# A change to a kernel

A Trainium2 kernel in Tile for eight cores. Each change is traced through the code before it is run; then its result is given, and at the end why.

## The inputs

From the reference program:

~~~python
kernel_name = 'mk_recurrent_d2_jaxref_r4_f5de78'
~~~

The reference program's inputs, by name, type and shape, before any split over the cores:

~~~text
L0_attn_x: bfloat16 [8, 512, 256]
L0_attn_w_qkv: bfloat16 [768, 256]
L0_attn_w_swiglu: bfloat16 [512, 256]
L0_attn_w_out: bfloat16 [256, 256]
L0_ffn_router_w1: bfloat16 [256, 128]
L0_ffn_router_w2: bfloat16 [128, 16]
L0_ffn_w1: bfloat16 [16, 256, 512]
L0_ffn_w2: bfloat16 [16, 256, 512]
L0_ffn_w3: bfloat16 [16, 512, 256]
L1_attn_ln_scale: bfloat16 [256]
L1_attn_ln_bias: bfloat16 [256]
L1_attn_wq: bfloat16 [256, 256]
L1_attn_wk: bfloat16 [256, 256]
L1_attn_wv: bfloat16 [256, 256]
L1_ffn_Wr: bfloat16 [256, 8]
L1_ffn_rb: bfloat16 [8]
L1_ffn_W1: bfloat16 [8, 256, 512]
L1_ffn_W2: bfloat16 [8, 512, 256]
L1_ffn_W3: bfloat16 [8, 256, 512]
L1_ffn_Ws1: bfloat16 [256, 512]
L1_ffn_Ws2: bfloat16 [512, 256]
L1_ffn_Ws3: bfloat16 [256, 512]
~~~

## The kernel

This version passes the check below. Parts that the changes do not touch are left out, as marked.

~~~python
import contextlib
import concourse.bass as bass
import concourse.tile as tile
from concourse import mybir
from concourse.libnrt import PhysicalAddress, logical_to_physical_core_id
from concourse.masks import make_identity
from concourse.replica_groups import get_dma_mask_from_physical
BF = mybir.dt.bfloat16
F32 = mybir.dt.float32
I32 = mybir.dt.int32
A = mybir.AluOpType
AF = mybir.ActivationFunctionType
AX = mybir.AxisListType
P = 128
# ... lines 15 to 25 left out
def kernel(tc, ins, outs):
    nc = tc.nc
    V, S, T, G, SP = nc.vector, nc.scalar, nc.tensor, nc.gpsimd, nc.sync
    out = outs[0]
    ins = {k: v[:] for k, v in ins.items()}
    with tc.sbuf_pool(name="const", bufs=1) as cp, tc.sbuf_pool(name="work", bufs=1) as wp, tc.sbuf_pool(name="we", bufs=8) as wep:
# ... lines 32 to 52 left out
        def load_pair(s1_, s2_, s3_):
            ts = []
            for nm, s_, pat in (("w1s", s1_, 0), ("w2s", s2_, 0), ("w3s", s3_, 1)):
                n = s_.shape[0]
                t_ = wep.tile([P, 2, 1024], BF, name=nm, tag=nm)
                if pat == 0:
                    v_ = t_[:, 0:n].rearrange("p e (k f) -> p e k f", k=2)
                else:
                    v_ = t_[:, 0:n].rearrange("p e (k f) -> p e k f", k=4)
                SP.dma_start(out=v_, in_=s_.rearrange("e (k p) f -> p e k f", p=P))
                ts.append(v_)
            return ts
        for q in range(8):
            e = slice(2 * q, 2 * q + 2)
            ew.append(load_pair(ins["L0_ffn_w1"][e], ins["L0_ffn_w2"][e], ins["L0_ffn_w3"][e]))
# ... lines 68 to 77 left out
        G.tensor_copy(lnTf[:], lnT[:])
# ... lines 79 to 88 left out
        ident = cp.tile([P, P], BF, name="ident")
        make_identity(nc, ident[:])
# ... lines 91 to 93 left out
        G.affine_select(
# ... lines 95 to 97 left out
        G.iota(iota1[:, 0, :], pattern=[[1, 64]], base=1, channel_multiplier=0, allow_small_or_imprecise_dtypes=True)
# ... lines 99 to 104 left out
        V.tensor_reduce(hmask[:], ident[:].rearrange("p (h d) -> p h d", d=16), AX.X, A.add)
        emask = cp.tile([P, 2], F32, name="emask")
        V.tensor_reduce(emask[:], hmask[:].rearrange("p (j t) -> p t j", t=2), AX.X, A.add)
        rev7 = cp.tile([1, 8], F32, name="rev7")
        G.iota(rev7[:], pattern=[[-1, 8]], base=7, channel_multiplier=0, allow_small_or_imprecise_dtypes=True)
# ... lines 110 to 112 left out
        def rsq(o, i):
            G.tensor_tensor(out=o, in0=i, in1=mhalf[:, 0 : i.shape[-1]], op=A.pow)
# ... lines 115 to 123 left out
        ) as rp:
# ... lines 125 to 127 left out
            with tc.manual_schedule(engines={mybir.EngineType.Activation, mybir.EngineType.PE}):
# ... lines 129 to 131 left out
                V.tensor_scalar(vv[:, 0:4], mv[:, :, 1], 1e-5, None, A.add)
                V.tensor_scalar(vv[:, 4:8], mv[:, :, 1], 1.0 + EPS, EPS * 1e-5, A.mult, A.add)
# ... lines 134 to 144 left out
                for k in range(2):
                    t = PS([P, 6, 128], BF)
                    for j in range(6):
                        T.transpose(t[:, j], wq_r[:, j, k * 128 : k * 128 + 128], ident[:])
                    S.copy(wqT[:, k], t[:].rearrange("p j c -> p (j c)"))
                xnT = W([P, 2, 512], BF, "xnT")
                t = PS([P, 2, 4, 128], BF)
                for i in range(4):
                    for k in range(2):
                        T.transpose(t[:, k, i], xn[:, i, k * 128 : k * 128 + 128], ident[:])
                V.tensor_copy(xnT[:].rearrange("p k c -> p (k c)"), t[:].rearrange("p k i c -> p (k i c)"))
                t = PS([P, 2, 4, 128], BF)
                for k in range(2):
                    for j in range(4):
                        T.transpose(t[:, k, j], wsg_r[:, j, k * 128 : k * 128 + 128], ident[:])
# ... lines 160 to 167 left out
                V.scalar_tensor_tensor(hs[:], hth[:], 1.0, hp[:], A.add, A.mult)
                lg = PS([64, 256])
                def logits():
                    t = PS([P, 2, 2, 128], BF)
                    for k in range(2):
                        for j in range(2):
                            T.transpose(t[:, k, j], wo_r[:, j, k * 128 : k * 128 + 128], ident[:])
# ... lines 175 to 188 left out
                G.tensor_scalar(ncc[:, :, 0], cc[:], -1.0, None, A.mult)
                G.tensor_copy(ncc[:, :, 1], cc[:])
                G.tensor_tensor(c2[:], ncc[:], ncc[:], A.mult)
                G.tensor_scalar(c2[:], c2[:], 1.0 / 256, None, A.mult)
                junk = W([P, 256], BF, "junk")
                qks = []
                for ii in range(2):
                    vps = PS([P, 2, 256])
                    s2 = slice(2 * ii, 2 * ii + 2)
                    for h in range(2):
                        i = 2 * ii + h
                        qk = PS([P, 2, 256])
                        qks.append(qk)
# ... lines 202 to 221 left out
                    for h in range(2):
                        i = 2 * ii + h
                        S.activation(vs[:, i], vps[:, h], AF.Copy, scale=cc[:, i : i + 1])
                    G.tensor_tensor(ssq[:, s2], ssq[:, s2], c2[:, s2], A.mult)
                    S.activation(lsq[:, s2], ssq[:, s2], AF.Ln, bias=cst[:, 1:2])
                    S.activation(rqk[:, s2], lsq[:, s2], AF.Exp, scale=-0.5)
                    G.tensor_tensor(rqk[:, s2], rqk[:, s2], ncc[:, s2], A.mult)
                cs = []
                for i in range(4):
                    S.activation(wkv[:, i, 0:256], qks[i][:, 1], AF.Exp, scale=rqk[:, i, 1:2])
                    G.tensor_tensor(wkv[:, i, 256:512], vs[:, i], wkv[:, i, 0:256], A.mult)
                    S.activation(eq[:, i], qks[i][:, 0], AF.Exp, scale=rqk[:, i, 0:1])
                def cumsum(i):
                    c = PS([P, 2, 256])
                    cs.append(c)
# ... lines 237 to 269 left out
                def denom(i):
                    den = rp.tile([P, 256], F32, name="den", tag="den", bufs=4)
                    S.activation(den[:], cs[i][:, 0], AF.Ln, bias=cst[:, 0:1])
                    kvs = rp.tile([P, 256], BF, name="kvs", tag="kvs", bufs=4)
                    S.copy(kvs[:], cs[i][:, 1])
                    G.tensor_tensor(den[:], den[:], lnq[:, i], A.add)
                    dens.append((den, kvs))
                def gated(i):
                    den, kvs = dens[i]
                    y1 = rp.tile([P, 256], BF, name="y1", tag="y1")
                    S.activation(y1[:], den[:], AF.Exp, scale=-1.0)
                    G.tensor_tensor(yy[:, i], kvs[:], y1[:], A.mult)
# ... lines 282 to 286 left out
                for j in range(2):
                    T.transpose(tmp_[:, j], mk[:, j * 128 : j * 128 + 128], ident[0:64, 0:64])
# ... lines 289 to 323 left out
                V.scalar_tensor_tensor(sm[:, 3:4], zz[:, 0:1], 1e-9, zz[:, 1:2], A.mult, A.add)
                V.tensor_copy(sm[0:32, 4:5], sm[32:64, 3:4])
                V.tensor_tensor(sm[0:32, 5:6], sm[0:32, 3:4], sm[0:32, 4:5], A.add)
# ... lines 327 to 332 left out
                def GA(hf):
                    for k in range(2):
# ... lines 335 to 345 left out
                        else:
                            S.copy(xeT[:, k, hf * 512 : hf * 512 + 512], g[:])
                ST = W([P, 8, 4, 128], BF, "ST")
                def STH(hf):
                    ts = [PS([P, 2, 4, 128], BF) for _ in range(2)]
                    for i in range(4):
                        for q in range(4):
                            T.transpose(
                                ts[q // 2][:, q % 2, i],
                                Sel[:, i, 8 * hf + 2 * q : 8 * hf + 2 * q + 2].rearrange("p e j -> p (e j)"),
                                ident[:],
# ... lines 357 to 376 left out
                def GU(q):
# ... lines 378 to 380 left out
                    for dst, ws in ((g, w1s), (u, w2s)):
                        for eo in range(2):
                            e = 2 * q + eo
                            for fb in range(4):
                                for k in range(2):
                                    T.matmul(
                                        dst[:, eo, fb],
# ... lines 388 to 392 left out
                    sg = rp.tile([P, 2, 4, 64], BF, name="sg0", tag="sg0")
                    S.activation(sg[:], g[:], AF.Silu)
                    hh = rp.tile([P, 2, 4, 64], BF, name="hh0", tag="hh0")
# ... lines 396 to 423 left out
                for j in range(2):
                    T.transpose(tmp2[:, j], wg[:, j * 128 : j * 128 + 128], ident[0:64, 0:64])
# ... lines 426 to 432 left out
                for i in range(4):
                    for k in range(2):
                        T.transpose(t[:, k, i], yy[:, i, k * 128 : k * 128 + 128], ident[:])
                S.copy(yT[:].rearrange("p k c -> p (k c)"), t[:].rearrange("p k i c -> p (k i c)"))
# ... lines 437 to 439 left out
                for fb in range(2):
# ... lines 441 to 446 left out
                    th = rp.tile([P, 512], BF, name="th5", tag="th5")
                    S.activation(th[:], g[:], AF.Silu)
                    V.tensor_tensor(zT[:, fb], th[:], u[:], A.mult)
                cmb = [PS([P, 2, 256]) for _ in range(2)]
# ... lines 451 to 459 left out
                for ii in range(2):
                    o = PS([P, 2, 256])
                    for h in range(2):
                        i = 2 * ii + h
                        for k in range(2):
                            T.matmul(o[:, h], zT[:, k, i * 128 : i * 128 + 128], woT[:, k], start=k == 0, stop=k == 1)
                    V.tensor_tensor(s0[:, 2 * ii : 2 * ii + 2], o[:], xn[:, 2 * ii : 2 * ii + 2], A.add)
# ... lines 467 to 474 left out
                x1 = wp.tile([P, 4, 256], F32, name="x1")
                sx = wp.tile([P, 4], F32, name="sx")
                sq = wp.tile([P, 4], F32, name="sq")
                for ii in range(2):
                    th = rp.tile([P, 2, 256], BF, name="th6", tag="th6")
                    S.activation(th[:], cmb[ii][:], AF.Silu)
                    b = rp.tile([P, 2, 256], BF, name="b6", tag="b6")
                    V.tensor_tensor(b[:], th[:], s0[:, 2 * ii : 2 * ii + 2], A.mult)
                    for h in range(2):
                        i = 2 * ii + h
                        V.scalar_tensor_tensor(
                            x1[:, i], b[:, h], 1.0, xt[:, i], A.mult, A.add, accum_out=sx[:, i : i + 1]
                        )
                S.preload_act_table_set("natural_log_exp_and_others")
                for i in range(3):
                    S.activation(junk[:], x1[:, i], AF.Square, accum_out=sq[:, i : i + 1])
                junk3 = W([P, 256], BF, "junk3")
                V.scalar_tensor_tensor(
                    junk3[:], x1[:, 3], 1.0, x1[:, 3], A.mult, A.mult, accum_out=sq[:, 3:4]
# ... lines 494 to 496 left out
        ) as rp, contextlib.ExitStack() as es:
            cur_pool[0] = wp1
            every = [wep.tile([P, 2, 1024], BF, name=nm, tag=nm) for nm in ("w1s", "w2s") * 2]
            again = [wep.tile([P, 2, 1024], BF, name="w3s", tag="w3s") for _ in range(4)]
            alert = W([P, 8], I32, "alert")
            G.memset(alert[:], 0)
# ... lines 503 to 511 left out
            xn2 = W([P, 4, 256], BF, "xn2")
# ... lines 513 to 515 left out
            va = W([P, 4, 16, 32], BF, "va")
            qm = W([P, 2, 2, 512], BF, "qm")
# ... lines 518 to 520 left out
            att = W([P, 4, 256], BF, "att")
            flgi = W([1, 32], I32, "flgi")
            G.memset(va[:], 1.0)
            with tc.psum_pool(name="psc", bufs=2) as pc, tc.psum_pool(name="psf", bufs=4) as pf:
                def PF(shape, dt=F32):
                    return pf.tile(shape, dt, name="pf", tag="pf")
                def expert(wts, chunks, fac, silu=False, late=0):
                    hT = rp.tile([P, 4, 512], BF, name="hT1", tag="hT1")
                    gs = {}
                    def gate(fb):
                        g = PF([P, 512])
                        for k in range(2):
                            T.matmul(g[:], wts[1][:, k, fb * 128 : fb * 128 + 128], x1T[:, k], start=k == 0, stop=k == 1)
                        th = rp.tile([P, 512], BF, name="th7", tag="th5")
                        if silu:
                            S.activation(th[:], g[:], AF.Silu)
                            a = th
                        else:
                            S.activation(th[:], g[:], AF.Tanh, scale=0.5)
                            if fb < late:
                                a = (th, g)
                            else:
                                a = rp.tile([P, 512], BF, name="a7", tag="a5")
                                V.scalar_tensor_tensor(a[:], th[:], 1.0, g[:], A.add, A.mult)
                        gs[fb] = a
                    def up(fb):
                        u = PF([P, 512])
                        for k in range(2):
                            T.matmul(u[:], wts[0][:, k, fb * 128 : fb * 128 + 128], x1T[:, k], start=k == 0, stop=k == 1)
                        if isinstance(gs[fb], tuple):
                            th, g = gs[fb]
                            gu = rp.tile([P, 512], BF, name="gu", tag="a5")
                            V.tensor_tensor(gu[:], g[:], u[:], A.mult)
                            G.scalar_tensor_tensor(hT[:, fb], th[:], 1.0, gu[:], A.add, A.mult)
                        else:
                            V.tensor_tensor(hT[:, fb], gs[fb][:], u[:], A.mult)
                    def down(i):
                        y = PF([P, 256])
# ... lines 559 to 562 left out
                        else:
                            V.scalar_tensor_tensor(yacc[:, i], y[:], fac(i), yacc[:, i], A.mult, A.add)
                    for fb in range(4):
                        chunks.append((0.53, lambda fb=fb: gate(fb)))
                        chunks.append((0.53, lambda fb=fb: up(fb)))
                    for i in range(4):
                        chunks.append((0.53, lambda i=i: down(i)))
                def max_attention():
                    with tc.For_i(0, 16, 1) as hh:
                        qh = rp.tile([16, 2, 512], BF, name="qh", tag="qh", bufs=1)
                        for a in range(2):
                            ps = PF([16, 512])
# ... lines 575 to 578 left out
                            V.tensor_copy(qh[:, a], ps[:])
                        for i in range(4):
                            ps = PF([P, 512])
                            T.matmul(ps[:], qh[:, 0, i * 128 : i * 128 + 128], qh[:, 1], start=True, stop=True)
                            nm = rp.tile([P, 4], F32, name="nm", tag="nm", bufs=1)
                            V.tensor_reduce(nm[:, 0:1], ps[:], AX.X, A.max)
                            V.tensor_scalar(nm[:, 1:2], nm[:, 0:1], -1.0 / 16, None, A.mult)
                            pr = rp.tile([P, 512], BF, name="pr", tag="pr", bufs=1)
# ... lines 587 to 590 left out
                            t = PF([P, 4, 128], BF)
                            for kt in range(4):
                                T.transpose(t[:, kt], pr[:, kt * 128 : kt * 128 + 128], ident[:])
                            pt = rp.tile([P, 4, 128], BF, name="pt", tag="pt", bufs=1)
                            V.tensor_copy(pt[:], t[:])
                            o = PF([P, 16])
                            for kt in range(4):
                                T.matmul(
                                    o[:],
                                    pt[:, kt],
                                    va[:, kt, bass.ds(hh, 1), 0:16].rearrange("p h d -> p (h d)"),
                                    start=kt == 0,
                                    stop=kt == 3,
                                )
                            V.tensor_scalar(att[:, i, bass.ds(hh * 16, 16)], o[:], nm[:, 3:4], None, A.mult)
# ... lines 606 to 612 left out
                V.tensor_scalar(vv1[:, 0:4], var1[:], 1e-5, None, A.add)
                V.tensor_scalar(vv1[:, 4:8], var1[:], 1.0 + 1e-6, 1e-11, A.mult, A.add)
                rr1 = W([P, 8], F32, "rr1")
                lr1 = W([P, 8], F32, "lr1")
                with tc.manual_schedule(engines={mybir.EngineType.Activation, mybir.EngineType.PE}):
# ... lines 618 to 621 left out
                    for i in range(4):
                        if i < 3:
                            V.tensor_scalar(
                                zn[:, i], x1[:, i], mean1[:, i : i + 1], rr1[:, 4 + i : 5 + i], A.subtract, A.mult
                            )
                        else:
                            S.activation(
                                zn[:, i], x1[:, i], AF.Identity, bias=nb[:, i : i + 1], scale=rr1[:, 4 + i : 5 + i]
                            )
                    for h in range(2):
                        tz = [PF([P, 2, 128], BF) for _ in range(2)]
                        for a in range(2):
                            for k in range(2):
                                T.transpose(tz[k][:, a], zn[:, 2 * h + a, k * 128 : k * 128 + 128], ident[:])
                        V.tensor_scalar(
# ... lines 637 to 641 left out
                            A.add,
# ... lines 643 to 651 left out
                    V.tensor_scalar(xn1[:, 3], x1[:, 3], mean1[:, 3:4], rr1[:, 3:4], A.subtract, A.mult)
                    def proj(g):
                        if g:
                            pk, pq = PF([P, 512]), PF([P, 512])
                            for ps, a in ((pk, 1), (pq, 0)):
                                for k in range(2):
                                    T.matmul(
                                        ps[:], wqk[:, a, k, g * 128 : g * 128 + 128], x2T[:, k], start=k == 0, stop=k == 1
                                    )
                            V.tensor_copy(kT[:, g], pk[:])
                            for a in range(2):
                                V.tensor_scalar(qm[:, g, a], pq[:], emask[:, a : a + 1], None, A.mult)
                            return
                        hs_ = [slice(0, 256), slice(256, 512)]
                        pks, pqs = [], []
                        for h in hs_:
                            pqs.append(PF([P, 256]))
                            pks.append(PF([P, 256]))
                            for ps, a in ((pqs[-1], 0), (pks[-1], 1)):
                                for k in range(2):
                                    T.matmul(ps[:], wqk[:, a, k, 0:128], x2T[:, k, h], start=k == 0, stop=k == 1)
                            V.tensor_scalar(qm[:, 0, 0, h], pqs[-1][:], emask[:, 0:1], None, A.mult)
                            if h.start == 0:
                                V.tensor_copy(kT[:, 0, h], pks[0][:])
                        V.tensor_copy(kT[:, 0, hs_[1]], pks[1][:])
                        for h, pq in zip(hs_, pqs):
                            V.tensor_scalar(qm[:, 0, 1, h], pq[:], emask[:, 1:2], None, A.mult)
                    proj(0)
# ... lines 680 to 695 stand in the diff
                            )
                        for a in range(2):
                            S.activation(pts[g, kt][:, 2 * a : 2 * a + 2], sc[a][:], AF.Exp, scale=1.0 / 16)
                    def pv(g):
                        oT = PF([P, 2, 256])
                        for par in range(2):
                            for kt in range(4):
# ... lines 703 to 718 stand in the diff
                            lambda: V.reciprocal(rd[:], t[:, :, :, 16:17]),
                            lambda: V.tensor_tensor(
                                att[:, q, cl].rearrange("p (h a d) -> p a h d", a=2, d=16),
                                t[:, :, :, 0:16],
# ... lines 723 to 729 stand in the diff
                        V.tensor_copy(os_[:], oT[:])
                        t = PF([P, 2, 2, 4, 32], BF)
                        for i in range(2):
                            for par in range(2):
                                T.transpose(
                                    t[:, i, par].rearrange("p h d -> p (h d)"),
                                    os_[:, par, i * 128 : i * 128 + 128],
# ... lines 737 to 791 stand in the diff
                                stages[0][n]()
                            if n:
                                stages[1][n - 1]()
                    def final_all():
                        fixed = W([P, 4, 256], BF, "fixed")
                        for ii in range(2):
                            sl = slice(2 * ii, 2 * ii + 2)
                            th = rp.tile([P, 2, 256], BF, name="th8", tag="th6")
                            S.activation(th[:], yacc[:, sl], AF.Silu, scale=2.0)
                            V.tensor_tensor(s1[:, sl], att[:, sl], xn2[:, sl], A.add)
                            b = rp.tile([P, 2, 256], BF, name="b8", tag="b6")
                            V.tensor_tensor(b[:], th[:], s1[:, sl], A.mult)
                            V.tensor_tensor(fixed[:, sl], b[:], x1[:, sl], A.add)
                        return fixed
                    LIMIT = 8 * 64 + 7
                    pieces = [(0, 256), (256, 128), (384, 128), (0, 512)]
                    def sem(r, p):
                        return cc_.sems[12 + r - 1 if p == 3 else 4 * p + r // 2]
                    def slot(r, p):
                        if p == 3:
                            return again[r // 2][:, r % 2]
                        t0, n = pieces[p]
                        return every[r // 2][:, r % 2, 2 * t0 : 2 * t0 + 2 * n]
                    def store(eng, r, p, ap):
                        t0, n = pieces[p]
                        eng.dma_start(
# ... lines 818 to 826 left out
                    def send(arm, r, p, src, dst=None):
                        phys = lambda k: logical_to_physical_core_id(arm.logical - r + k, arm.node_id_4)
                        pa = PhysicalAddress.from_phys(phys(0), node_id=arm.node_id_4)
                        cc_.remote_dma(
                            slot(r, p) if dst is None else dst,
# ... lines 832 to 847 left out
                    def send_first():
                        cc_.wait_entry_barrier(synchronizes=[e[:] for e in every + again] + [alert[:]])
                        half0 = mines[0][:, 0:2].rearrange("p i d -> p (i d)")
# ... lines 851 to 868 left out
                    steps = [(g, kt) for g in range(4) for kt in range(4)]
                    step(*steps[0])
                    def vproj(ii):
                        ps = PF([P, 2, 16, 16])
                        for h in range(2):
                            i = 2 * ii + h
# ... lines 875 to 882 left out
                        V.tensor_copy(va[:, 2 * ii : 2 * ii + 2, :, 0:16], ps[:])
                    tx = [PF([P, 4, 128], BF) for _ in range(2)]
                    for i in range(4):
                        for k in range(2):
                            T.transpose(tx[k][:, i], xn1[:, i, k * 128 : k * 128 + 128], ident[:])
# ... lines 888 to 891 left out
                    lp = PF([P, 4, 8])
# ... lines 893 to 898 left out
                    V.tensor_tensor(sel[:], raw[:], rbb[:].unsqueeze(1).to_broadcast([P, 4, 8]), A.add)
# ... lines 900 to 907 left out
                    def extremes():
                        tt = lambda o, a, b, op: G.tensor_tensor(o, a, b, op)
                        for a in range(2):
# ... lines 911 to 913 left out
                            else:
                                tt(y[:], qm[:, :, 0], qm[:, :, 1], A.add)
                                tt(x[:], y[:], y[:], A.mult)
                            for n in (256, 128):
                                tt(y[:, :, 0:n], x[:, :, 0:n], x[:, :, n : 2 * n], A.add)
                                tt(x[:, :, 0:n], y[:, :, 0:n], y[:, :, 0:n], A.mult)
                            tt(x[:, :, 0:64], x[:, :, 0:64], x[:, :, 64:128], A.add)
                            tt(fin[:, 2 * a : 2 * a + 2], x[:, :, 0:32], x[:, :, 32:64], A.add)
                        for n in (16, 8, 4, 2, 1):
                            tt(fin[:, :, 0:n], fin[:, :, 0:n], fin[:, :, n : 2 * n], A.add)
                        tt(pw[:], fin[:, :, 0], mhalf[:, 12:16], A.pow)
                        tt(pw[:, 2:4], pw[:, 0:2], pw[:, 2:4], A.mult)
                    def guard():
                        qkm = pw[:, 2:4]
                        bnd = PF([1, 2, 8])
# ... lines 929 to 933 left out
                        V.tensor_scalar(bm[:, 1:2], bm[:, 0:1], 1.0, None, A.add)
# ... lines 935 to 943 left out
                    G.memset(warn[:], 0)
# ... lines 945 to 949 left out
                    SlT = W([P, 4, 128], BF, "SlT")
# ... lines 951 to 960 left out
                    def slots():
# ... lines 962 to 969 left out
                        G.tensor_tensor(Slw[:], Sl[:], wsel[:, :, 2:4].unsqueeze(3).to_broadcast([P, 4, 2, 64]), A.mult)
                    def gather():
                        g = PF([P, 2, 128])
# ... lines 973 to 982 left out
                    def slot_weights():
                        t = PF([P, 4, 128], BF)
                        for i in range(4):
                            T.transpose(t[:, i], Slw[:, i].rearrange("p a c -> p (a c)"), ident[:])
                        V.tensor_copy(SlT[:], t[:])
                    C = {}
                    def cup(which):
                        u = PF([P, 4, 2, 64])
                        for a in range(2):
                            for fb in range(4):
                                for k in range(2):
                                    T.matmul(
                                        u[:, fb, a],
                                        rk[2 + a][which][:, k, fb * 128 : fb * 128 + 128],
                                        xg[:, k, 64 * a : 64 * a + 64],
                                        start=k == 0,
                                        stop=k == 1,
                                    )
                        if which:
                            th = rp.tile([P, 4, 2, 64], BF, name="th7", tag="th5")
                            S.activation(th[:], u[:], AF.Tanh, scale=0.5)
                            C["a"] = rp.tile([P, 4, 2, 64], BF, name="a7", tag="a5")
                            V.scalar_tensor_tensor(C["a"][:], th[:], 1.0, u[:], A.add, A.mult)
                        else:
                            C["h"] = W([P, 4, 2, 64], BF, "ch")
                            V.tensor_tensor(C["h"][:], C["a"][:], u[:], A.mult)
                    def cdown():
                        y = PF([P, 256])
                        for fb in range(4):
                            for a in range(2):
                                T.matmul(
                                    y[64 * a : 64 * a + 64],
                                    C["h"][:, fb, a],
                                    rk[2 + a][2][:, fb],
                                    start=fb == 0,
                                    stop=fb == 3,
# ... lines 1019 to 1029 stand in the diff
                        ts = [wep.tile([P, 2, 1024], BF, name=nm, tag=nm) for nm in ("w1s", "w2s", "w3s")]
                        res = []
                        for a, e in enumerate(es_):
                            vs_ = []
                            for t_, s_, n in zip(ts, ("W1", "W3", "W2"), (2, 2, 4)):
                                v_ = t_[:, a].rearrange("p (k f) -> p k f", k=n)
                                eng.dma_start(
                                    out=v_,
                                    in_=ins["L1_ffn_" + s_][bass.ds(e, 1)].rearrange("e (k p) f -> p (e k) f", p=P),
                                )
                                vs_.append(v_)
                            res.append(vs_)
                        return res
                    def routing():
                        cnt = PF([1, 32])
                        posp = PF([P, 4, 8])
                        T.matmul(cnt[:], ones[:, 0:1], mk1[:].rearrange("p i e -> p (i e)"), start=True, stop=True)
                        for i in range(4):
                            for j in range(i + 1):
                                T.matmul(
                                    posp[:, i], (tri if j == i else ones)[:], mk1[:, j], start=j == 0, stop=j == i
                                )
                        V.tensor_tensor(pos1[:], posp[:], mk1[:], A.mult)
                        key = W([1, 8], F32, "key")
                        V.tensor_reduce(key[:], cnt[:].rearrange("p (i e) -> p e i", e=8), AX.X, A.add)
                        V.scalar_tensor_tensor(key[:], key[:], 8.0, rev7[:], A.mult, A.add)
                        key8 = W([1, 8], F32, "key8")
                        V.max(key8[:], key[:])
                        R["key8"] = key8
                        V.tensor_copy(flgi[:, 0:8], key8[:])
                        V.tensor_scalar(flgi[:, 8:16], flgi[:, 0:8], 7, 7, A.bitwise_and, A.bitwise_xor)
                        _, idx = nc.values_load_multi_w_load_instructions(
                            flgi[:, 8:16], engines=[mybir.EngineType.SP, mybir.EngineType.DVE], min_val=0, max_val=7, skip_runtime_bounds_check_because=WHY
                        )
                        rk.extend(load_experts(idx[0:2]) + load_experts(idx[2:4]))
                        R["idx"] = idx
                    def weights():
                        tt = W([P, 4, 8], F32, "tt")
                        V.tensor_scalar(tt[:], mk1[:], 1.0, 1e30, A.subtract, A.mult)
                        V.tensor_tensor(tt[:], tt[:], raw[:], A.add)
                        m1 = W([P, 4], F32, "m1")
                        V.tensor_reduce(m1[:], tt[:], AX.X, A.max)
                        V.tensor_tensor(tt[:], tt[:], m1[:].unsqueeze(2).to_broadcast([P, 4, 8]), A.subtract)
                        p8 = W([P, 4, 8], F32, "p8")
                        S.activation(p8[:], tt[:], AF.Exp)
                        sm1 = W([P, 4], F32, "sm1")
                        V.tensor_reduce(sm1[:], p8[:], AX.X, A.add)
                        V.reciprocal(sm1[:], sm1[:])
                        V.tensor_scalar(sm1[:], sm1[:], 0.5, None, A.mult)
                        V.tensor_tensor(w8[:], p8[:], sm1[:].unsqueeze(2).to_broadcast([P, 4, 8]), A.mult)
                        pick(range(4))
                        slots()
                    ex = [[], [], []]
                    expert([w_[:, 0] for w_ in sw], ex[0], None)
                    for r in range(2):
# ... lines 1085 to 1093 stand in the diff
                    total = sum(c for c, _ in fills) + 3 * 1.5 + 1.06
                    for i in range(4):
                        G.tensor_tensor(xn2[:, i], zn[:, i], lnb[:, 0], A.mult)
                        G.tensor_tensor(xn2[:, i], xn2[:, i], lnb[:, 1], A.add)
                    spent, done = 0.0, 0
                    s1 = W([P, 4, 256], BF, "zn")
                    vproj(1)
                    for n, s_ in enumerate(steps):
                        if n < 2:
                            continue
                        step(*s_)
                        if n == 11:
# ... lines 1106 to 1115 stand in the diff
                            spent += 1.06
                        while done < len(fills) and (n == 15 or spent + fills[done][0] / 2 < total * (n - 1) / 12.5):
                            fills[done][1]()
                            spent += fills[done][0]
                            done += 1
                            if done == n_first:
# ... lines 1122 to 1127 stand in the diff
                        fl = []
                        expert(wts, fl, fac, silu=True)
                        for _, f in fl:
                            f()
                    def overflow(r):
                        ov = rp.tile([P, 4], F32, name="ov", tag="ov")
                        V.tensor_scalar(ov[:], pr[:, :, r - 2], 64.0, 2.0, A.is_gt, A.mult)
# ... lines 1135 to 1141 stand in the diff
                            with tc.If(keys[2] > LIMIT):
                                overflow(2)
                                with tc.If(keys[3] > LIMIT):
                                    overflow(3)
                            with tc.If(keys[4] > 7):
                                _, R["idx"] = nc.values_load_multi_w_load_instructions(
                                    flgi[:, 8:16],
                                    engines=[mybir.EngineType.Pool, mybir.EngineType.DVE],
                                    min_val=0,
                                    max_val=7,
                                    skip_runtime_bounds_check_because=WHY,
                                )
                                pick(range(4, 8))
                                for r in (4, 6):
                                    for a, wts in enumerate(load_experts(R["idx"][r : r + 2], G)):
                                        run_expert(wts, lambda i, r=r + a: wsel[:, i, r : r + 1])
                            with tc.If(flags[0] > 0):
                                max_attention()
                                S.preload_act_table_set("silu_and_others")
                            fixed = final_all()
            which = load(alert[0:1, :], [mybir.EngineType.Pool])
            bad = load(flgi[:, 17:18], [mybir.EngineType.Pool])
            whole = fixed[:].rearrange("p i d -> p (i d)")
            three = [mybir.EngineType.Pool, mybir.EngineType.SP, mybir.EngineType.Activation]
            for arm in tc.SwitchCoreId(three, n=512):
                r = arm.logical % 8
                if r:
                    for p in (1, 2):
                        send(arm, r, p, mines[0][:, 1 + p])
                    with tc.If(bad[0] > LIMIT):
                        send(arm, r, 3, whole)
                else:
                    for p in (1, 2):
# ... lines 1175 to 1179 left out
                        store(S, 0, p, mines[0][:, 1 + p])
                    with tc.If(bad[0] > LIMIT):
                        store(G, 0, 3, whole)
                    for s in range(1, 8):
                        with tc.If(which[s] > LIMIT):
                            receive(arm, [s], 3)
                            store(G, s, 3, slot(s, 3))
~~~

## The check

Each version is built for the chip and then run in the instruction-level simulator with its race detector on. The run must end, and the outputs must be finite and agree with the reference within bounds. A version can fail by a data race, a semaphore race, a deadlock, NaN or inf, wrong values, a read of memory that it has not written, or a refusal by the build. The simulator fills memory that was never written with NaN and refuses most reads of bytes that still belong to an earlier tile. Tile gives a tile its slot at its first write; tiles of one tag take their slots in the order in which the code first writes them, while other ready work may be reordered; a deadlock over slots is found when the kernel is built. The race detector takes semaphore waits and drains, with what follows from them, as order. Queue order serves between TensorE's matmuls and transposes, except in the row-tile case below; on another engine it does not order a compute instruction's write after an earlier compute instruction's read, whatever the distance. It also counts as data races, when nothing orders them, two engines on one PSUM bank and 32-partition quadrant, reads included; two matmuls from different row tiles of one tiling mode into one bank and quadrant; and two Pool instructions in which different Q7 cores both read or both write the same 16 partitions, the cores being counted from each operand's start partition. A wait on an engine's compute instruction covers its earlier compute instructions. Most reads of SBUF or PSUM bytes last written under another tensor's name are refused, padding included.

## Change 1, to the kernel above

~~~diff
--- before.py
+++ after.py
@@ -680,16 +680,20 @@
                     for i in range(3):
                         G.tensor_scalar(xn1[:, i], x1[:, i], mean1[:, i : i + 1], rr1[:, i : i + 1], A.subtract, A.mult)
                     pts = {}
-                    groups = [(0, 0), (0, 1), (1, 0), (1, 1)]
                     def step(g, kt):
-                        qh, hg = groups[g]
                         pts[g, kt] = rp.tile([P, 4, 2, 256], BF, name="pts", tag="pts", bufs=6)
                         sc = [pc.tile([P, 2, 2, 256], F32, name="sc", tag="sc") for _ in range(2)]
-                        for h in range(4):
+                        for j in range(4 if g < 2 else 8):
+                            h = j % 4
+                            if g < 2:
+                                hg, cols, dst = g, slice(0, 256), sc[h // 2][:, h % 2]
+                            else:
+                                hg, cols = j // 4, slice(128 * g, 128 * g + 128)
+                                dst = sc[h // 2][:, h % 2, hg].rearrange("p (a q) -> p a q", a=2)
                             T.matmul(
-                                sc[h // 2][:, h % 2],
+                                dst,
                                 kT[32 * h : 32 * h + 32, hg, kt * 128 : kt * 128 + 128],
-                                qm[32 * h : 32 * h + 32, hg, :, 256 * qh : 256 * qh + 256],
+                                qm[32 * h : 32 * h + 32, hg, :, cols],
                                 start=True,
                                 stop=True,
                                 tile_position=(32 * h, 0),
@@ -703,16 +707,29 @@
                                 for h in range(4):
                                     T.matmul(
                                         oT[32 * h : 32 * h + 32, par],
-                                        va[:, kt, 8 * groups[g][1] + 2 * h + par],
+                                        va[:, kt, 8 * g + 2 * h + par],
                                         pts[g, kt][:, h, par],
                                         start=kt == 0,
                                         stop=kt == 3,
                                         tile_position=(0, 32 * h),
                                     )
                         return oT
-                    def attend(g, i, t):
-                        qh, hg = groups[g]
-                        q = 2 * qh + i
+                    def pvq(g):
+                        oT = [PF([P, 2, 128]) for _ in range(2)]
+                        last = g == 3
+                        for a, b, c in [(x, y, z) for x in range(4 if last else 2) for y in range(2) for z in range(2 if last else 4)]:
+                            kt, hg, par = (a, b, c) if last else (c, a, b)
+                            for h in range(4):
+                                T.matmul(
+                                    oT[hg][32 * h : 32 * h + 32, par],
+                                    va[:, kt, 8 * hg + 2 * h + par],
+                                    pts[g, kt][:, h, hg, 128 * par : 128 * par + 128],
+                                    start=kt == 0 and (par == 0 or not last),
+                                    stop=kt == 3,
+                                    tile_position=(0, 32 * h),
+                                )
+                        return oT
+                    def attend(q, hg, t):
                         cl = slice(128 * hg, 128 * hg + 128)
                         rd = rp.tile([P, 2, 4, 1], F32, name="rd", tag="rd")
                         return [
@@ -723,7 +740,7 @@
                                 rd[:].to_broadcast([P, 2, 4, 16]),
                                 A.mult,
                             ),
-                            lambda: (G if g < 2 else V).tensor_tensor(s1[:, q, cl], att[:, q, cl], xn2[:, q, cl], A.add),
+                            lambda: (G if q < 2 else V).tensor_tensor(s1[:, q, cl], att[:, q, cl], xn2[:, q, cl], A.add),
                         ]
                     def pv2(g, oT):
                         os_ = rp.tile([P, 2, 256], BF, name="os", tag="os")
@@ -737,55 +754,52 @@
                                     ident[:],
                                 )
                         for i in range(2):
-                            for f in attend(g, i, t[:, i]):
+                            for f in attend(i, g, t[:, i]):
                                 f()
-                    def gate_half(ii):
-                        sl = slice(2 * ii, 2 * ii + 2)
-                        th = rp.tile([P, 2, 256], BF, name="th8", tag="th6")
+                    def unpack(hg, o):
+                        t = PF([P, 2, 4, 32], BF)
+                        for par in range(2):
+                            T.transpose(t[:, par].rearrange("p h d -> p (h d)"), o[:, par], ident[:])
+                        return t
+                    def pv2q(g, oT):
+                        os_ = [rp.tile([P, 2, 128], BF, name="osl", tag="osl") for _ in range(2)]
+                        for hg in range(2):
+                            V.tensor_copy(os_[hg][:], oT[hg][:])
+                            for f in attend(g, hg, unpack(hg, os_[hg])):
+                                f()
+                    def gate(sl):
+                        n = sl.stop - sl.start
+                        th = rp.tile([P, n, 256], BF, name="th8", tag="th6")
                         S.activation(th[:], yacc[:, sl], AF.Tanh)
-                        sb = rp.tile([P, 2, 256], BF, name="sb", tag="sb")
+                        sb = rp.tile([P, n, 256], BF, name="sb", tag="sb")
                         V.scalar_tensor_tensor(sb[:], th[:], 1.0, yacc[:, sl], A.add, A.mult)
                         return sb
                     mines = []
                     def first_half():
                         mines.append(W([P, 4, 256], BF, "xn1"))
-                        sb = gate_half(0)
+                        sb = gate(slice(0, 2))
                         b = rp.tile([P, 2, 256], BF, name="b8", tag="b6")
                         V.tensor_tensor(b[:], sb[:], s1[:, 0:2], A.mult)
                         G.tensor_tensor(mines[0][:, 0:2], b[:], x1[:, 0:2], A.add)
-                    def second_half():
-                        oT = [PF([P, 256]) for _ in range(2)]
-                        for kt in range(4):
-                            for par in range(2):
-                                for h in range(4):
-                                    T.matmul(
-                                        oT[par][32 * h : 32 * h + 32],
-                                        va[:, kt, 8 + 2 * h + par],
-                                        pts[3, kt][:, h, par],
-                                        start=kt == 0,
-                                        stop=kt == 3,
-                                        tile_position=(0, 32 * h),
-                                    )
-                        sb = gate_half(1)
-                        os_ = rp.tile([P, 2, 256], BF, name="os", tag="os")
-                        for par in range(2):
-                            S.copy(os_[:, par], oT[par][:])
-                        tl = []
-                        for i in range(2):
-                            t = PF([P, 2, 4, 32], BF)
-                            for par in range(2):
-                                T.transpose(
-                                    t[:, par].rearrange("p h d -> p (h d)"),
-                                    os_[:, par, i * 128 : i * 128 + 128],
-                                    ident[:],
-                                )
-                            tl.append(t)
-                        bs = [rp.tile([P, 256], BF, name="b9", tag="b9") for _ in range(2)]
-                        stages = [attend(3, i, tl[i]) for i in range(2)]
-                        for i in range(2):
-                            stages[i] += [
-                                lambda i=i: V.tensor_tensor(bs[i][:], sb[:, i], s1[:, 2 + i], A.mult),
-                                lambda i=i: V.tensor_tensor(mines[0][:, 2 + i], bs[i][:], x1[:, 2 + i], A.add),
+                    def third():
+                        sb = gate(slice(2, 3))
+                        b = rp.tile([P, 256], BF, name="b9", tag="b9")
+                        V.tensor_tensor(b[:], sb[:, 0], s1[:, 2], A.mult)
+                        V.tensor_tensor(mines[0][:, 2], b[:], x1[:, 2], A.add)
+                    def fourth():
+                        oT = pvq(3)
+                        sb = gate(slice(3, 4))
+                        os_ = [rp.tile([P, 2, 128], BF, name="osl", tag="osl") for _ in range(2)]
+                        S.copy(os_[0][:], oT[0][:])
+                        V.tensor_copy(os_[1][:], oT[1][:])
+                        tl = [unpack(hg, os_[hg]) for hg in range(2)]
+                        b = rp.tile([P, 2, 128], BF, name="b9", tag="b9")
+                        stages = [attend(3, hg, tl[hg]) for hg in range(2)]
+                        for hg in range(2):
+                            cl = slice(128 * hg, 128 * hg + 128)
+                            stages[hg] += [
+                                lambda hg=hg, cl=cl: V.tensor_tensor(b[:, hg], sb[:, 0, cl], s1[:, 3, cl], A.mult),
+                                lambda hg=hg, cl=cl: V.tensor_tensor(mines[0][:, 3, cl], b[:, hg], x1[:, 3, cl], A.add),
                             ]
                         for n in range(6):
                             if n < 5:
@@ -1019,11 +1033,11 @@
                                 )
                         C["y"] = W([P, 256], BF, "cy")
                         V.tensor_copy(C["y"][:], y[:])
-                    def scatter(ii):
-                        o = PF([P, 2, 256])
-                        for h in range(2):
-                            T.matmul(o[:, h], SlT[:, 2 * ii + h], C["y"][:], start=True, stop=True)
-                        sl = slice(2 * ii, 2 * ii + 2)
+                    def scatter(sl):
+                        n = sl.stop - sl.start
+                        o = PF([P, n, 256])
+                        for h in range(n):
+                            T.matmul(o[:, h], SlT[:, sl.start + h], C["y"][:], start=True, stop=True)
                         V.tensor_tensor(yacc[:, sl], o[:], yacc[:, sl], A.add)
                     R = {}
                     def load_experts(es_, eng=SP):
@@ -1085,9 +1099,11 @@
                         expert(LazyWts(rk, r), ex[r + 1], lambda i, r=r: wsel[:, i, r : r + 1])
                     fills = ex[0][:8] + ex[1][:2] + ex[0][8:] + ex[1][2:8]
                     fills += [(0.55, gather)] + ex[2][:4] + [(0.53, lambda: cup(1)), (0.53, lambda: cup(0))]
-                    fills += ex[2][4:8] + ex[1][8:10] + [(0.3, slot_weights), (0.6, cdown)] + ex[2][8:10] + [(0.27, lambda: scatter(0))]
+                    fills += ex[2][4:8] + ex[1][8:10] + [(0.3, slot_weights), (0.6, cdown)] + ex[2][8:10] + [(0.27, lambda: scatter(slice(0, 2)))]
                     n_first = len(fills) + 2
-                    fills += ex[1][10:] + ex[2][10:] + [(0.27, lambda: scatter(1))]
+                    fills += ex[1][10:11] + ex[2][10:11] + [(0.15, lambda: scatter(slice(2, 3)))]
+                    n_third = len(fills) + 2
+                    fills += ex[1][11:] + ex[2][11:] + [(0.15, lambda: scatter(slice(3, 4)))]
                     fills.insert(1, (0.2, routing))
                     fills.insert(5, (0.1, weights))
                     osd = {}
@@ -1106,10 +1122,10 @@
                             guard()
                         g, kt = s_
                         if g > 0 and kt == 1:
-                            osd[g - 1] = pv(g - 1)
+                            osd[g - 1] = pv(g - 1) if g < 3 else pvq(g - 1)
                             spent += 1.2
                         if g > 0 and kt == 2:
-                            pv2(g - 1, osd[g - 1])
+                            (pv2 if g < 3 else pv2q)(g - 1, osd[g - 1])
                             spent += 0.3
                         if n == 2:
                             proj(1)
@@ -1122,6 +1138,8 @@
                                 flags = load(flgi[:, 16:18])
                                 first_half()
                                 send_first()
+                            if done == n_third:
+                                third()
                         if n == 4:
                             extremes()
                     def run_expert(wts, fac):
@@ -1135,7 +1153,7 @@
                         V.tensor_tensor(wsel[:, :, r], wsel[:, :, r], ov[:], A.mult)
                         run_expert(rk[r], lambda i: wsel[:, i, r : r + 1])
                     with tc.manual_schedule(engines={mybir.EngineType.Activation, mybir.EngineType.PE, mybir.EngineType.DVE}):
-                        second_half()
+                        fourth()
                         with tc.If(flags[1] > LIMIT):
                             keys = load(flgi[:, 0:8])
                             S.preload_act_table_set("silu_and_others")
~~~

### Trace

1. The hunks in order.
- `step`: `groups` goes. Slots g=0,1 use head group `hg=g` with `cols` 0:256. Slots g=2,3 use both head groups with 128 columns, in 8 matmuls into the `sc` tiles (`pc`).
- `pv` indexes `va` with `8 * g`. The new `pvq` takes two PF tiles `[P, 2, 128]`. `attend` takes `(q, hg, t)`, and its last lambda picks its engine by `q`.
- `pv2` calls `attend(i, g, ...)`. New are `unpack`, `pv2q` (tag `osl`), `gate(sl)`, `third` and `fourth`; `second_half` is gone.
- `scatter(sl)` takes a slice.
- `fills` is split, and `n_third` is added.
- The loop calls `pvq`/`pv2q` for g-1=2, and `third()` at `done == n_third`.
- `fourth()` replaces `second_half()`.

2. Score matmuls. `sc` is `[P, 2, 2, 256]` F32, 4 KiB, so `h % 2` picks a 2 KiB bank. For g=2, j=0 gives h=0, hg=0, cols 256:384, with dst `sc[0][:, 0, 0]` viewed as 2x128. j=4 gives h=0, hg=1, the other half of the same bank. j=7 gives h=3, hg=1, `sc[1][:, 1, 1]`. For g=3 cols are 384:512. Do two row tiles meet in one bank? Each h keeps its own (tile, bank) pair, and j and j+4 are the same row tile. The second `start=True` in a bank clears only bits, not data, as the Trainium skill's PSUM page states, and the hg=0 group has already finished. Both operands are 32 rows deep, and the moving operand `[32, 2, 128]` matches dst. Closed.

3. Operand readiness in `step`. `proj(1)` runs at n=2, and hg=1 is first read at n=4 (g=1). `proj(0)` writes all 512 columns of group 0 beforehand. Closed by `if n == 2: proj(1)`.

4. The layout of `pts` for g=2,3 is `[h, hg, (a q)]`. `pvq` reads `pts[g, kt][:, h, hg, 128 * par : 128 * par + 128]`, so par matches a. `va` takes `8 * hg + 2 * h + par`, at most 8+6+1=15. Indices agree.

5. Accumulation flags in `pvq`. For g=2 the order is hg, par, kt: one group finishes before the next start in that bank. For g=3 the order is kt, hg, par, so the two par groups interleave in one bank. At kt=0, par=0 each h has `start=True` and clears bank x quadrant h. At kt=0, par=1 there is no start, and columns 128:256 have clear bits. By the PSUM page a matmul without `first_mm` overwrites where the bit is clear. At kt=1 both halves accumulate, and neither is cleared again. This is the one-start idiom with disjoint columns. Closed for the `start` flags.

6. PF slots. `pf` has `bufs=4`. `pvq(2)` at n=13 holds two until `pv2q` at n=14. Between them the remaining fills are `down` and `scatter`, which take one tile each and release it to VectorE. `fourth` takes two for oT and two for `tl`, as the removed `second_half` did. For `osl`, two live tiles need two slots in `rp`; the passing code held two `b9` tiles live together, written before either was released, so the default depth allows it. No cycle appears.

7. `attend` for g=0,1 now gets q=i, hg=g, so `s1[:, 0:2]` is complete after `pv2(1)` at g=2, kt=2, n=10. `first_half` is reached at `n_first`. Its timing is counted with that of `third` below.

8. Count of `fills` before the inserts: 8+2+4+6 = 20; gather, 4 and two cups make 27; 4+2+2+2+1 make 38. So `n_first` = 40. The next three (`ex[1][10]`, `ex[2][10]`, scatter of tile 2) make 41, so `n_third` = 43. Three more make 44, and the inserts at positions 1 and 5 make 46. The 43rd fill is therefore `scatter(slice(2, 3))`, as intended.

9. Cost sum. There are 36 expert chunks and 2 cups at 0.53: 20.14. Gather 0.55, slot_weights 0.3, cdown 0.6, scatters 0.27+0.15+0.15, routing 0.2 and weights 0.1 add 2.32. The fills sum to 22.46, and `total` = 22.46 + 4.5 + 1.06 = 28.02.

10. When does `first_half` run? Fills before the 40th cost 22.46 - 1.21 (last three) - 1.21 (41st to 43rd) - 0.27 = 19.77. Other spending at n=12 is 1.5+1.5+1.06 = 4.06. 19.77+4.06+0.135 = 23.97 is below 28.02*11/12.5 = 24.66, so it runs at n=12. At n=11 the limit is 22.42, so not earlier. The data was ready at n=10. Closed.

11. When does `third` run, and is `s1[:, 2]` written by then? `third` reads `V.tensor_tensor(b[:], sb[:, 0], s1[:, 2], A.mult)`. The writer is `attend(2, hg, ...)` inside `pv2q(2)`, called under `if g > 0 and kt == 2` with g=3, hence n=14. Nothing ties `done == n_third` to n=14 except the spending rule.

12. At n=13 (g=3, kt=1): `osd[2] = pvq(2)` is built, and other spending becomes 4.06+1.2 = 5.26. Fills before the 43rd cost 22.46 - 1.21 - 0.15 = 21.10. The test is 21.10+5.26+0.075 = 26.435 < 28.02*12/12.5 = 26.90. It is true. The 42nd also passes (25.83+0.265 = 26.10). At n=12 the 43rd fails: 25.235 against 24.66. So `done` reaches 43 during n=13 and `third()` is called there, one iteration before `pv2q(2)`. The margin is 0.46, much larger than any rounding.

13. What lies in `s1[:, 2]` then? `s1 = W([P, 4, 256], BF, "zn")` is a fresh tile under the name used earlier for `zn`. By n=13 only `attend(0, ...)` and `attend(1, ...)` have written `s1`, tiles 0 and 1. No line before `third` writes tile 2 of the new tile. Does dependency tracking save it? Tile orders accesses by the code's order, so the later write in `pv2q` becomes a write after this read and cannot feed it. The helper `W` is in left-out lines, so the exact slot is not visible. Either way the bytes were never written under this tile: they are unwritten, or are the old `zn` data.

14. Remaining places. `gate(slice(2, 3))` needs `yacc[:, 2]`: ex[0], ex[1][10], ex[2][10] and the scatter precede it. `mines[0]` exists since `first_half`. `fourth` reads `s1[:, 3, cl]` after its own `attend` lambdas, whose list order places that add before the multiply. These close.

15. Weighing. Banks, `start` flags, slots and layouts hold. The certain fault is `third()` at n=13, reading `s1[:, 2]` before `pv2q(2)` at n=14 writes it. The simulator refuses most reads of bytes of an earlier tile and fills unwritten bytes with NaN, so a refused read is expected first. Should the reused name let the stale data through, wrong values would follow.

Verdict before the run: it reads memory that it has not written, or goes out of bounds (chance of passing: 4 in 100).

### Result

The version read memory that it had not written, or went out of bounds.

~~~text
concourse.bass_interp.WorkerFailure: Worker process crashed during simulation: 1 (exit code 1), 3 (exit code 1), 4 (exit code 1), 6 (exit code 1), 7 (exit code 1)
Worker 1 raised RuntimeError: Attempt to read data for sbuf tensor zn_1268 (id: 187) accessed memory that's potentially conflicting with
- zn_1110 (line 34, id: 149)
(The other workers' errors are in this exception's `raised`, and on stderr.)
~~~

## Why change 1 failed

Another version passed the same check. Against the failing version (the hunks that bear on the fault; 2 others are left out):

~~~diff
--- before.py
+++ after.py
@@ -1114,6 +1120,7 @@
                     spent, done = 0.0, 0
                     s1 = W([P, 4, 256], BF, "zn")
                     vproj(1)
+                    at14 = len(fills) + 1
                     for n, s_ in enumerate(steps):
                         if n < 2:
                             continue
@@ -1127,6 +1134,8 @@
                         if g > 0 and kt == 2:
                             (pv2 if g < 3 else pv2q)(g - 1, osd[g - 1])
                             spent += 0.3
+                            if n == 14:
+                                at14 = done + 1
                         if n == 2:
                             proj(1)
                             spent += 1.06
@@ -1138,7 +1147,7 @@
                                 flags = load(flgi[:, 16:18])
                                 first_half()
                                 send_first()
-                            if done == n_third:
+                            if done == max(n_third, at14):
                                 third()
                         if n == 4:
                             extremes()
~~~

`s1 = W([P, 4, 256], BF, "zn")` is a new tile in the place of the old `zn`. The message refuses a read of `zn_1268` over bytes of `zn_1110`. It does not name the instruction; of the printed reads of `s1`, only `V.tensor_tensor(b[:], sb[:, 0], s1[:, 2], A.mult)` in `third` comes before the write of what it reads.

`n_third` is 43. At n=12 the fill loop stops with `done` at 41. At n=13 the 43rd fill passes its test: 26.36 + 0.075 = 26.435 against 28.02 * 12 / 12.5 = 26.90. `third()` therefore runs there. The first writer of `s1[:, 2]` is `attend(2, hg, ...)` in `pv2q(2)`, called at n=14. Tile's dependencies follow code order, so that write comes after the read.

The repair starts `at14` at `len(fills) + 1` = 47, out of reach, and sets it to `done + 1` after `pv2q`. With `done` at 44 it becomes 45, and `done == max(n_third, at14)` fires at the 45th fill in n=14. This cures the order.

The deciding rule, that most reads of bytes that still belong to an earlier tile are refused, comes from the message and the check. The code shows harm on a chip too: `mines[0][:, 2]` would be built from stale `zn` bytes, is not rebuilt, and is sent as p=1.

The trace in hindsight. Steps 11 to 13 decided it. The sums recount: 40, 43 and 46 fills, 22.46, 28.02, and 26.435 against 26.90.

Step 6 is false in "written before either was released". In the removed loop, n=4 calls `stages[0][4]`, the last read of `bs[0]`, before `stages[1][3]`, the first write of `bs[1]`. The `b9` tiles thus showed nothing about the depth of `rp`, which is left out. The build finished, which settles the doubt about an `osl` slot deadlock.

Step 13 left open where `W` places the tile; the message shows that the bytes still belonged to the earlier `zn`. The flags of step 5 for g=3 stand later in the code than the refused read, and this run did not test them; not run to an end.

To carry over. When work is hung on a cost-driven fill counter, compute the loop trip at which the counter fires and compare it with the trip that writes each tile the work reads.
